# Selector logits with packed high and low weight halves in one stationary operand, and the final layer norm's last pass moved from the Vector engine to the Scalar engine

A Trainium2 kernel in raw Bass, reviewed for correctness before it was run.

## The reference

~~~python
import numpy as np
import jax
import jax.numpy as jnp
def _softmax(x, axis=-1):
    return jax.nn.softmax(x, axis=axis)
def _gelu(x):
    return jax.nn.gelu(x, approximate=True)
def _silu(x):
    return jax.nn.silu(x)
def _sigmoid(x):
    return jax.nn.sigmoid(x)
def _layernorm(x, axis=-1, eps=1e-05):
    m = jnp.mean(x, axis=axis, keepdims=True)
    v = jnp.var(x, axis=axis, keepdims=True)
    return (x - m) / jnp.sqrt(v + eps)
def _scatter_add(tgt, idx, src, axis=0):
    return tgt.at[idx].add(src)
def _segment_sum(src, seg, n):
    return jax.ops.segment_sum(src, seg, n)
kernel_name = 'mk_seq_postln_d1_jaxref_r4_360aa1'
def setup_inputs(seed: int=0):
    np.random.seed(seed)
    _w = jnp.asarray
    def _L0_attn_setup():
        import math
        import jax, jax.numpy as jnp
        import numpy as np
        EPS_SUM = 1e-07
        EPS_NORM = 1e-12
        def _l2norm(x, axis):
            n = jnp.sqrt(jnp.sum(x * x, axis=axis, keepdims=True))
            return x / jnp.maximum(n, EPS_NORM)
        key = jax.random.key(seed)
        ks = jax.random.split(key, 5)
        b, N, C = (4, 1024, 256)
        x = jax.random.normal(ks[0], (b, N, C), dtype=jnp.float32)
        Wqkv = jax.random.normal(ks[1], (C, 3 * C), dtype=jnp.float32) / math.sqrt(C)
        bqkv = jax.random.normal(ks[2], (3 * C,), dtype=jnp.float32) * 0.01
        Wln = jax.random.normal(ks[3], (C, C), dtype=jnp.float32) / math.sqrt(C)
        bln = jax.random.normal(ks[4], (C,), dtype=jnp.float32) * 0.01
        return {'x': x, 'Wqkv': Wqkv, 'bqkv': bqkv, 'Wln': Wln, 'bln': bln}
    _L0_attn_in = _L0_attn_setup()
    def _L0_ffn_setup():
        import jax, jax.numpy as jnp
        import numpy as np
        B, S, D = (4, 1024, 256)
        E, H = (16, 128)
        key = jax.random.key(seed)
        k0, k1, k2, k3 = jax.random.split(key, 4)
        std = 1.0 / np.sqrt(D)
        input_tensor = jax.random.normal(k0, (B, S, D), dtype=jnp.float32)
        expert_sel = jax.random.normal(k1, (E, D), dtype=jnp.float32) * std
        keys = jax.random.normal(k2, (E, D, H), dtype=jnp.float32) * std
        values = jax.random.normal(k3, (E, H, D), dtype=jnp.float32) * (1.0 / np.sqrt(E * H))
        return {'input_tensor': input_tensor, 'expert_sel': expert_sel, 'keys': keys, 'values': values}
    _L0_ffn_in = _L0_ffn_setup()
    _d = {'L0_attn_x': _L0_attn_in['x'], 'L0_attn_Wqkv': _L0_attn_in['Wqkv'], 'L0_attn_bqkv': _L0_attn_in['bqkv'], 'L0_attn_Wln': _L0_attn_in['Wln'], 'L0_attn_bln': _L0_attn_in['bln'], 'L0_ffn_expert_sel': _L0_ffn_in['expert_sel'], 'L0_ffn_keys': _L0_ffn_in['keys'], 'L0_ffn_values': _L0_ffn_in['values']}
    _x0 = _d['L0_attn_x']
    _d['L0_attn_x'] = jax.random.normal(jax.random.fold_in(jax.random.key(seed), 1), (8, 1024, 256), dtype=_x0.dtype)
    del _x0
    return _d
def reference(L0_attn_x, L0_attn_Wqkv, L0_attn_bqkv, L0_attn_Wln, L0_attn_bln, L0_ffn_expert_sel, L0_ffn_keys, L0_ffn_values):
    def _L0_attn_ref(x, Wqkv, bqkv, Wln, bln):
        import math
        import jax, jax.numpy as jnp
        import numpy as np
        EPS_SUM = 1e-07
        EPS_NORM = 1e-12
        def _l2norm(x, axis):
            n = jnp.sqrt(jnp.sum(x * x, axis=axis, keepdims=True))
            return x / jnp.maximum(n, EPS_NORM)
        b, N, C = x.shape
        qkv = x @ Wqkv + bqkv
        q, k, v = jnp.split(qkv, 3, axis=2)
        q = q - q.mean(axis=2, keepdims=True)
        k = k - k.mean(axis=2, keepdims=True)
        q2 = q * q
        k2 = k * k
        q2 = q2 / (q2.sum(axis=2, keepdims=True) + EPS_SUM)
        q2 = _l2norm(q2, axis=-1)
        k2 = k2 / (k2.sum(axis=2, keepdims=True) + EPS_SUM)
        k2 = _l2norm(k2, axis=-2)
        kv = jnp.einsum('bnc,bnd->bcd', k2, v)
        t2 = jnp.einsum('bnc,bcd->bnd', q2, kv) / math.sqrt(N)
        return (v + t2) @ Wln + bln
    def _L0_ffn_ref(input_tensor, expert_sel, keys, values):
        import jax, jax.numpy as jnp
        import numpy as np
        B, S, D = (4, 1024, 256)
        E, H = (16, 128)
        sel = jax.nn.sigmoid(jnp.einsum('bsd,ed->bse', input_tensor, expert_sel))
        scores = jax.nn.relu(jnp.einsum('bsd,edh->bseh', input_tensor, keys))
        out = jnp.einsum('bseh,ehv,bse->bsv', scores, values, sel)
        return out
    x = L0_attn_x
    x = _layernorm(x + _L0_attn_ref(x, L0_attn_Wqkv, L0_attn_bqkv, L0_attn_Wln, L0_attn_bln), axis=-1)
    x = _layernorm(x + _L0_ffn_ref(x, L0_ffn_expert_sel, L0_ffn_keys, L0_ffn_values), axis=-1)
    return x
_drawn_inputs = setup_inputs
def setup_inputs(seed=0):
    import zlib
    import numpy as np
    out = dict(_drawn_inputs(seed))
    spreads = {}
    factors = {'L0_attn_bln': 8.0}
    for name, (base, spread) in spreads.items():
        noise = np.random.default_rng([zlib.crc32(name.encode()), seed]).standard_normal(out[name].shape)
        drawn = base * np.exp(spread * noise) if base else spread * noise
        out[name] = jnp.asarray(drawn.astype(out[name].dtype))
    for name, factor in factors.items():
        out[name] = (out[name] * factor).astype(out[name].dtype)
    return out
~~~

## The kernel before

This version passed the check below.

Parts that the change does not touch are left out, as marked.

~~~python
from contextlib import ExitStack
import concourse.bass as bass
from concourse import mybir
F32 = mybir.dt.float32
F32R = mybir.dt.float32r
ALU = mybir.AluOpType
ACT = mybir.ActivationFunctionType
AX_X = mybir.AxisListType.X
P = 128
B, N, C = 8, 1024, 256
E, H = 16, 128
M = C // P
T = N // P
GT = 4
GN = GT * P
G = T // GT
STEPS = G * E
LAG = 1
EPS_SUM = 1e-7
EPS_NORM = 1e-12
EPS_LN = 1e-5
LIFT = 2.0 ** 20
WPIECES = 8
WPIECE = 2 * M * E * H // WPIECES
PLAN = {
    0: [("QT", 2)], 1: [("QT", 3)], 2: [("OT", 0)], 3: [("OT", 1), ("Y", 4)],
    4: [("Y", 5), ("XT", 4)], 5: [("Y", 6), ("XT", 5)], 6: [("Y", 7), ("XT", 6)],
    7: [("XT", 7), ("QK", 0)], 8: [("QK", 1)], 9: [("GG", 0), ("LG", 1)], 10: [("QK", 2), ("GG", 1)],
# ... lines 29 to 34 left out
RING_KINDS = ("QT", "Y", "XT", "LG", "OT", "KS", "KV")
SPLIT_XT = {4: 0, 8: 1}
SPLIT_X = {5: 0, 10: 1, 13: 2, 16: 3}
BIAS_X = {9: 0, 14: 1, 28: 2, 29: 3}
SCALE_Q = {19: (0,), 20: (1,), 21: (2, 3), 30: (4, 5), 31: (6, 7)}
FIRST_STEP = min(SPLIT_XT)
LAST_STEPS = 5
PIECE_STEPS = ((-1, 9), (-1, 12), (-1, 15), (-1, 17), (0, 1), (0, 3), (0, 5), (0, 7))
PIECE_LOADS = ((-1, 15), (-1, 16), (-1, 18), (-1, 19), (0, 2), (0, 3))
# ... lines 44 to 64 left out
RING = ring_uses()
RING_AT = {u[:4]: n for n, u in enumerate(RING)}
def build_program(nc, x, xT, wqk, wvT, wln, b_qk, b_v, b_ln, esel, keys, values, ident_in, out):
    with ExitStack() as ctx:
        def sb(name, shape, dt=F32):
            return ctx.enter_context(nc.sbuf_tensor(name, shape, dt))
        def bank(name):
            return ctx.enter_context(nc.psum_tensor(name, [P, 512], F32))
        def sem(name):
            return ctx.enter_context(nc.semaphore(name))
        keys_h, keys_l = sb("keys_h", [P, E, M, H], F32R), sb("keys_l", [P, E, M, H], F32R)
        vals_h, vals_l = sb("vals_h", [P, E, C], F32R), sb("vals_l", [P, E, C], F32R)
        wqk_h, wqk_l = sb("wqk_h", [P, M, 2 * C], F32R), sb("wqk_l", [P, M, 2 * C], F32R)
        wvl_h, wvl_l = sb("wvl_h", [P, M, C], F32R), sb("wvl_l", [P, M, C], F32R)
        esel_h, esel_l = sb("esel_h", [P, M, P], F32R), sb("esel_l", [P, M, P], F32R)
        qk_bias = sb("qk_bias", [P, 2 * C])
        bvl = sb("bvl", [P, C])
        out_bias = sb("out_bias", [P, C])
        ident = sb("ident", [P, P])
        ones = sb("ones", [P, P])
        eps_ln = sb("eps_ln", [P, 1])
        x_raw = sb("x_raw", [P, T, C])
        xT_raw = sb("xT_raw", [P, M, GN])
        xT_h, xT_l = sb("xT_h", [P, G, M, GN], F32R), sb("xT_l", [P, G, M, GN], F32R)
# ... lines 89 to 108 left out
        x1T_h, x1T_l = sb("x1T_h", [P, G, M, GN], F32R), sb("x1T_l", [P, G, M, GN], F32R)
        sel = sb("sel", [E, GN])
        sel_rows = sb("sel_rows", [P, E // 4, GN])
        sel_all = sb("sel_all", [P, 2, GN])
        gated = sb("gated", [P, GN])
        gated_h, gated_l = sb("gated_h", [P, 2, GN], F32R), sb("gated_l", [P, 2, GN], F32R)
        oT = sb("oT", [P, M, GN])
        z = sb("z", [P, 2, 2, C])
        z_stats, z_mv = sb("z_stats", [P, 2, 2, 6]), sb("z_mv", [P, 2, 2, 2])
        z_std, z_rstd = sb("z_std", [P, 2, 2]), sb("z_rstd", [P, 2, 2])
        w_stage = [oT[:].rearrange("p a n -> p (a n)"), z[:].rearrange("p a t c -> p (a t c)")]
        wqk_raw = x1[:, 0:4, :].rearrange("p (m a) c -> p m a c", m=M)
        wvT_raw, wln_raw = x1[:, 4:6, :], x1[:, 6:8, :]
        wqk_mean = sb("wqk_mean", [P, 6])
        bqk_raw = sel_all[:, 0].rearrange("p (a c) -> p a c", a=2)
        bln_raw = y[:, 1]
        bv_col = sb("bv_col", [P, M])
        bv_wide = y[:, 0].rearrange("p (m n) -> p m n", m=M)
        esel_raw = sb("esel_raw", [P, M, E])
# ... lines 128 to 144 left out
        (q_lifted, q_rooted, q_floored, q_max, q_scale_set, g_hi, g_lo, cols_summed, cols_copied,
         cols_rooted, cols_inverted, kv_projected, cols_scaled) = map(sem, (
             "q_lifted", "q_rooted", "q_floored", "q_max", "q_scale_set", "g_hi", "g_lo", "cols_summed",
             "cols_copied", "cols_rooted", "cols_inverted", "kv_projected", "cols_scaled"))
        kv_summed, kv_hi, kv_lo = map(sem, ("kv_summed", "kv_hi", "kv_lo"))
        q_scaled = sem("q_scaled")
        q_transposed, qT_hi, qT_lo = map(sem, ("q_transposed", "qT_hi", "qT_lo"))
        (y_projected, y_added, y_stated, y_aggregated, y_rooted, y_inverted, x1_made, x1_transposed,
         x1T_hi, x1T_lo) = map(sem, (
             "y_projected", "y_added", "y_stated", "y_aggregated", "y_rooted", "y_inverted", "x1_made",
             "x1_transposed", "x1T_hi", "x1T_lo"))
        logits_made, sel_made, rows_in = map(sem, ("logits_made", "sel_made", "rows_in"))
        sel_spread, up_made, gate_applied, gated_hi, gated_lo, down_made = map(sem, (
            "sel_spread", "up_made", "gate_applied", "gated_hi", "gated_lo", "down_made"))
        o_copied = sem("o_copied")
        (o_transposed, z_added, z_stated, z_aggregated, z_rooted, z_inverted, out_made) = map(sem, (
            "o_transposed", "z_added", "z_stated", "z_aggregated", "z_rooted", "z_inverted",
            "out_made"))
        stored = [sem("stored0"), sem("stored1")]
        stood = sem("stood")
        def tile(b, t):
            return b * T + (t + 1)
        def pair(b, p):
            return b * (T // 2) + (p + 1)
        def half(b, h):
            return b * G + (h + 1)
        def out_pair(it, goff, p):
            return it * (2 * G) + (goff * 2 + p + 1)
        def at_least(eng, sm, count):
# ... lines 174 to 179 left out
        def ring_place(it, s, kind, a):
            rep = it if isinstance(it, int) else 1
            n = RING_AT[(rep, s, kind, a)]
            if n < 2:
                return ring_bank[n % 2], None, 0
            pit, ps, pkind, pa, poff = RING[n - 2]
            b = it + (pit - rep) + poff
            if pkind == "OT":
                return ring_bank[n % 2], z_added, out_pair(it + (pit - rep), poff, pa)
            read = {"QT": lambda: (qT_lo, pair(b, pa)), "Y": lambda: (y_added, tile(b, pa)),
                    "XT": lambda: (x1T_lo, tile(b, pa)), "LG": lambda: (sel_made, half(b, pa)),
                    "KS": lambda: (cols_copied, b + 1), "KV": lambda: (kv_summed, b * M + M)}[pkind]()
            return (ring_bank[n % 2],) + read
        def ring_of(it, s, kind, a):
            rep = it if isinstance(it, int) else 1
            return ring_bank[RING_AT[(rep, s, kind, a)] % 2]
        def planned(it, s, kinds):
            return [(k, a, off) for k, a, off in stages(it if isinstance(it, int) else 1, s) if k in kinds]
        def has(it, off, lo=0):
            return not isinstance(it, int) or lo <= it + off < B
# ... lines 200 to 228 left out
        def _(sp):
# ... lines 230 to 245 left out
            def move_rows(it, off, g):
                stand_at(sp, sel_made, half(it + off, g))
                at_least(sp, sel_spread, (it + off) * STEPS + g * E)
                for j in range(4):
                    sp.dma_start(sel_rows[0:P:32, j], sel[j:E:4, :]).then_inc(rows_in, 16)
            sp.dma_start(xT_raw[:], xT[0, :, 0]).then_inc(xT_in, 16)
            sp.dma_start(wqk_raw, wqk).then_inc(w_qk_in, 16)
# ... lines 253 to 275 left out
                        store_pair(it, off, a)
            run(sp, step)
            for p in range(2):
                sp.wait_ge(stored[p], 16 * G * B)
        @block.gpsimd
        def _(pool):
            nc.gpsimd.memset(ones[:], 1.0).then_inc(constants_set, 1)
            nc.gpsimd.memset(eps_ln[:], EPS_LN).then_inc(constants_set, 1)
            nc.gpsimd.memset(esel_h[:].bitcast(F32), 0.0).then_inc(constants_set, 1)
            nc.gpsimd.memset(esel_l[:].bitcast(F32), 0.0).then_inc(constants_set, 1)
            def weights_lo(i):
                pool.wait_ge(piece_hi, i + 1)
                nc.gpsimd.tensor_tensor(piece(i, 1), w_stage[i % 2], piece(i, 0).bitcast(F32),
                                        ALU.subtract).then_inc(piece_lo, 1)
            for i in range(WPIECES):
                if PIECE_STEPS[i][0] < 0:
                    weights_lo(i)
            def spread_group(grp):
                pool.wait_ge(rows_in, grp * 64 + 64)
                for e in range(E):
                    stand_at(pool, gate_applied, grp * E + (e - 1))
# ... lines 297 to 309 left out
        def _(act):
            def copy(dst, src, **kw):
                return nc.scalar.activation(dst, src, ACT.Copy, **kw)
            def setup_hi():
                act.wait_ge(setup_dve, 3)
                copy(wqk_h[:], wqk_raw.rearrange("p m a c -> p m (a c)")).then_inc(setup_act, 1)
                act.wait_ge(setup_pe, 1)
                copy(wvl_h[:].rearrange("p m c -> p (m c)"), down_bank[0][:]).then_inc(setup_act, 1)
                act.wait_ge(constants_set, 4)
                act.wait_ge(small_in, 64)
                copy(esel_h[:, :, 0:E], esel_raw[:]).then_inc(setup_act, 1)
            def weights_hi(i):
                act.wait_ge(piece_in[i % 2], 16 * (i // 2 + 1))
                copy(piece(i, 0), w_stage[i % 2]).then_inc(piece_hi, 1)
            def split_hi(it, s):
                if s in SPLIT_XT and has(it, 1):
                    h = SPLIT_XT[s]
                    at_least(act, xT_in, (it + 1) * (16 * G) + 16 * (h + 1))
                    at_least(act, y_projected, tile(it, GT * h + GT - 1))
                    copy(xT_h[:, h], xT_raw[:]).then_inc(xT_hi, 1)
                if s in SPLIT_X and has(it, 1):
                    i = SPLIT_X[s]
                    at_least(act, x_in[i // 2], (it + 1) * 16 + 16)
                    at_least(act, g_added, tile(it + 1, 2 * i - 1))
                    copy(x_h[:], x_raw[:, 2 * i:2 * i + 2]).then_inc(x_hi, 1)
            def squares(b, t):
                n = tile(b, t)
# ... lines 337 to 347 left out
            def k_normalised_hi(b, t):
                n = tile(b, t)
                act.wait_ge(k_scaled, n)
                at_least(act, g_added, n - 2)
                at_least(act, kv_projected, b)
                copy(k2_h[:, t % 2], k2[:, t % 2], scale=k_scale[:, t % 2:t % 2 + 1]).then_inc(k_hi, 1)
                at_least(act, k4_summed, n - 1)
                nc.scalar.activation(k4[:], k2[:, t % 2], ACT.Square,
                                     scale=k_scale[:, t % 2:t % 2 + 1]).then_inc(k_fourth, 1)
            def early(it, s):
                for kind, t, off in planned(it, s - 1, ("QK", "KS")):
                    if kind == "QK":
                        k_normalised_hi(it + off, t)
                        if t == T - 1:
                            act.wait_ge(q_lifted, it + off + 1)
                            nc.scalar.activation(q_root[:], q4_lifted[:], ACT.Sqrt).then_inc(q_rooted, 1)
                    else:
                        act.wait_ge(cols_copied, it + off + 1)
                        nc.scalar.activation(col_norm[:], col_sums[:, 0:M], ACT.Sqrt).then_inc(cols_rooted, 1)
            def late(it, s):
                for kind, a, off in planned(it, s, ("QK", "GG", "KV", "QT", "Y", "XT", "LG", "OT")):
                    b = it + off
                    if kind == "QK":
                        squares(b, a)
                    elif kind == "GG" and a == T - 1:
                        act.wait_ge(g_added, tile(b, a))
                        copy(gT_h[:].rearrange("p m c -> p (m c)"), g_bank[:]).then_inc(g_hi, 1)
                    elif kind == "KV":
                        for m in range(M):
                            act.wait_ge(kv_summed, b * M + m + 1)
                            act.wait_ge(cols_scaled, b + 1)
                            at_least(act, y_projected, b * T)
                            copy(kvw_h[:, m], kvw[:, m], scale=col_scale[:, m, 0:1]).then_inc(kv_hi, 1)
                    elif kind == "QT":
                        act.wait_ge(q_transposed, pair(b, a))
                        at_least(act, y_projected, tile(b, 2 * a - 3))
                        copy(qT_h[:, a % 2].rearrange("p t m n -> p (t m n)"),
                             ring_of(it, s, kind, a)[:]).then_inc(qT_hi, 1)
                    elif kind == "Y":
                        act.wait_ge(y_aggregated, tile(b, a))
                        nc.scalar.activation(y_std[:, a % 2:a % 2 + 1], y_mv[:, a % 2, 1:2], ACT.Sqrt,
                                             bias=eps_ln[:]).then_inc(y_rooted, 1)
                    elif kind == "XT":
                        g, i = divmod(a, GT)
                        act.wait_ge(x1_transposed, tile(b, a))
                        at_least(act, up_made, (b - 1) * STEPS + (g + 1) * E)
                        copy(x1T_h[:, g, :, i * P:(i + 1) * P],
                             ring_of(it, s, kind, a)[:, 0:C].rearrange("p (m n) -> p m n", m=M)
                             ).then_inc(x1T_hi, 1)
                    elif kind == "LG":
                        act.wait_ge(logits_made, half(b, a))
                        at_least(act, rows_in, b * (64 * G) + 64 * a)
                        nc.scalar.activation(sel[:], ring_of(it, s, kind, a)[0:E, :],
                                             ACT.Sigmoid).then_inc(sel_made, 1)
                    elif kind == "OT":
                        n = out_pair(it, off, a)
                        act.wait_ge(z_aggregated, 2 * n)
                        nc.scalar.activation(z_std[:, a], z_mv[:, a, :, 1], ACT.Sqrt,
                                             bias=eps_ln[:]).then_inc(z_rooted, 1)
            def step(it, s):
                early(it, s)
                if step_exists(it, s):
                    f = step_no(it, s)
                    act.wait_ge(gate_applied, f + 1)
                    at_least(act, down_made, f - 1)
                    copy(gated_h[:, s % 2], gated[:]).then_inc(gated_hi, 1)
                late(it, s)
                split_hi(it, s)
# ... lines 416 to 419 left out
                if (s - LAG) % E == E - 1 and step_exists(it, s, LAG):
# ... lines 421 to 426 left out
                    for m in range(M):
                        copy(oT[:, m], down_bank[m][:]).then_inc(o_copied, 1)
            run(act, step)
        @block.vector
        def _(dve):
            V = nc.vector
            dve.wait_ge(w_qk_in, 16)
            dve.wait_ge(bias_in, 16)
            V.tensor_reduce(wqk_mean[:, 0:4], wqk_raw.rearrange("p m a c -> p (m a) c"), AX_X,
                            ALU.add).then_inc(setup_dve, 1)
            V.tensor_reduce(wqk_mean[:, 4:6], bqk_raw, AX_X, ALU.add).then_inc(setup_dve, 1)
            dve.wait_ge(setup_dve, 2)
            wqk_flat = wqk_raw.rearrange("p m a c -> p (m a) c")
            V.tensor_scalar(wqk_mean[:], wqk_mean[:], 1.0 / C, None, ALU.mult).then_inc(means_made, 1)
            dve.wait_ge(means_made, 1)
            for i in range(4):
                last = V.tensor_scalar(wqk_flat[:, i], wqk_flat[:, i], wqk_mean[:, i:i + 1], None, ALU.subtract)
            last.then_inc(setup_dve, 1)
            for a in range(2):
                last = V.tensor_scalar(qk_bias[:, a * C:(a + 1) * C], bqk_raw[:, a], wqk_mean[:, 4 + a:5 + a],
                                       None, ALU.subtract)
            last.then_inc(setup_dve, 1)
            def setup_qk():
                dve.wait_ge(setup_act, 1)
                V.tensor_tensor(wqk_l[:], wqk_raw.rearrange("p m a c -> p m (a c)"), wqk_h[:].bitcast(F32),
                                ALU.subtract).then_inc(setup_dve, 1)
                dve.wait_ge(small_in, 64)
                dve.wait_ge(constants_set, 4)
                for m in range(M):
                    last = V.tensor_scalar(bv_wide[:, m], ones[:], bv_col[:, m:m + 1], None, ALU.mult)
                last.then_inc(setup_dve, 1)
                dve.wait_ge(setup_act, 2)
                V.tensor_tensor(wvl_l[:].rearrange("p m c -> p (m c)"), down_bank[0][:],
                                wvl_h[:].bitcast(F32).rearrange("p m c -> p (m c)"),
                                ALU.subtract).then_inc(setup_dve, 1)
            def setup_rest():
                dve.wait_ge(setup_pe, 2)
                V.tensor_copy(bvl[:], down_bank[1][:, 0:C]).then_inc(setup_dve, 1)
                dve.wait_ge(setup_dve, 8)
                V.tensor_tensor(out_bias[:], bvl[:], bln_raw, ALU.add).then_inc(setup_dve, 1)
                dve.wait_ge(setup_act, 3)
                V.tensor_tensor(esel_l[:, :, 0:E], esel_raw[:], esel_h[:, :, 0:E].bitcast(F32),
                                ALU.subtract).then_inc(setup_dve, 1)
                dve.wait_ge(setup_dve, 10)
            def split_lo(it, s):
                if s - 1 in SPLIT_XT and has(it, 1):
                    h = SPLIT_XT[s - 1]
                    dve.wait_ge(xT_hi, half(it + 1, h))
                    V.tensor_tensor(xT_l[:, h], xT_raw[:], xT_h[:, h].bitcast(F32),
                                    ALU.subtract).then_inc(xT_lo, 1)
                if s - 1 in SPLIT_X and has(it, 1):
# ... lines 478 to 481 left out
                if s in BIAS_X and has(it, 1):
# ... lines 483 to 485 left out
                    V.tensor_tensor(pair_x, pair_x, out_bias[:].unsqueeze(1).broadcast_to((P, 2, C)),
                                    ALU.add).then_inc(x_biased, 1)
            def layer_norm(dst, src, mv, rstd):
                return V.tensor_scalar(dst, src, mv[:, 0:1], rstd, ALU.subtract, ALU.mult)
            def early(it, s):
                for kind, a, off in planned(it, s - 1, ("QK", "GG", "KS", "KV", "QT", "Y", "XT", "OT")):
                    b = it + off
                    if kind == "QK":
                        dve.wait_ge(k_squared, tile(b, a))
                        V.tensor_scalar(k_sum_eps[:, a % 2:a % 2 + 1], k_sum[:, a % 2:a % 2 + 1], EPS_SUM,
                                        None, ALU.add).then_inc(k_eps, 1)
                        dve.wait_ge(k_eps, tile(b, a))
                        V.reciprocal(k_scale[:, a % 2:a % 2 + 1],
                                     k_sum_eps[:, a % 2:a % 2 + 1]).then_inc(k_scaled, 1)
                        if a == T - 1:
# ... lines 501 to 503 left out
                            V.tensor_scalar(q_floor[:], q_sum[:], EPS_SUM, EPS_NORM * LIFT, ALU.add,
                                            ALU.mult).then_inc(q_floored, 1)
                    elif kind == "GG" and a == T - 1:
                        dve.wait_ge(g_hi, b + 1)
# ... lines 508 to 510 left out
                    elif kind == "KS":
# ... lines 512 to 514 left out
                        V.tensor_scalar(col_scale[:], col_scale[:], float(N) ** -0.5, None,
                                        ALU.mult).then_inc(cols_scaled, 1)
                    elif kind == "KV":
                        for m in range(M):
# ... lines 519 to 535 left out
                    elif kind == "XT":
                        g, i = divmod(a, GT)
                        dve.wait_ge(x1T_hi, tile(b, a))
                        V.tensor_tensor(x1T_l[:, g, :, i * P:(i + 1) * P],
                                        ring_of(it, s - 1, kind, a)[:, 0:C].rearrange("p (m n) -> p m n", m=M),
                                        x1T_h[:, g, :, i * P:(i + 1) * P].bitcast(F32),
                                        ALU.subtract).then_inc(x1T_lo, 1)
                    elif kind == "OT":
                        n = out_pair(it, off, a)
                        dve.wait_ge(z_rooted, n)
                        V.reciprocal(z_rstd[:, a], z_std[:, a]).then_inc(z_inverted, 1)
                        dve.wait_ge(z_inverted, n)
                        for i in range(2):
                            layer_norm(z[:, a, i], z[:, a, i], z_mv[:, a, i],
                                       z_rstd[:, a, i:i + 1]).then_inc(out_made, 1)
            def late(it, s):
                for kind, a, off in planned(it, s, ("QK",)):
                    dve.wait_ge(qk_projected, tile(it + off, a))
                    at_least(dve, q_fourth, tile(it + off, a) - 1)
                    V.tensor_tensor(qk[:], qk_bank[:], qk_bias[:], ALU.add).then_inc(qk_biased, 1)
                for kind, a, off in planned(it, s - 1, ("QK",)):
                    n = tile(it + off, a)
                    p = a % 2
                    dve.wait_ge(k_hi, n)
# ... lines 560 to 562 left out
                    if a == 0:
                        at_least(dve, cols_summed, it + off)
                        V.tensor_scalar(k2_total[:], k2[:, p], k_scale[:, p:p + 1], None,
                                        ALU.mult).then_inc(k_summed, 1)
                    else:
                        dve.wait_ge(k_summed, n - 1)
                        V.scalar_tensor_tensor(out=k2_total[:], in0=k2[:, p], scalar=k_scale[:, p:p + 1],
                                               in1=k2_total[:], op0=ALU.mult, op1=ALU.add).then_inc(k_summed, 1)
                    dve.wait_ge(k_fourth, n)
                    if a == 0:
                        V.tensor_copy(k4_total[:], k4[:]).then_inc(k4_summed, 1)
                    else:
                        dve.wait_ge(k4_summed, n - 1)
                        V.tensor_tensor(k4_total[:], k4_total[:], k4[:], ALU.add).then_inc(k4_summed, 1)
                    if a == T - 1:
                        b = it + off
                        dve.wait_ge(q_rooted, b + 1)
                        dve.wait_ge(q_floored, b + 1)
                        V.tensor_tensor(q_root[:], q_root[:], q_floor[:], ALU.max).then_inc(q_max, 1)
                        dve.wait_ge(q_max, b + 1)
                        V.reciprocal(q_scale[:], q_root[:]).then_inc(q_scale_set, 1)
                for kind, a, off in planned(it, s, ("KS", "KV", "Y", "OT")):
                    b = it + off
                    if kind == "KS":
                        dve.wait_ge(cols_summed, b + 1)
                        sums = ring_of(it, s, kind, a)
                        V.tensor_scalar(col_sums[:, 0:M].rearrange("p a b -> p (a b)"), sums[:, 0:2 * M],
                                        EPS_NORM ** 2, None, ALU.max)
                        V.tensor_copy(col_sums[:, M:2 * M].rearrange("p a b -> p (a b)"),
                                      sums[:, 2 * M:4 * M]).then_inc(cols_copied, 1)
                    elif kind == "KV":
                        dve.wait_ge(kv_projected, b + 1)
                        for m in range(M):
                            V.scalar_tensor_tensor(out=kvw[:, m], in0=bvl[:], scalar=col_sums[:, M + m, 0:1],
                                                   in1=ring_of(it, s, kind, a)[:, m * C:(m + 1) * C],
                                                   op0=ALU.mult, op1=ALU.add).then_inc(kv_summed, 1)
                    elif kind == "Y":
                        n = tile(b, a)
                        dve.wait_ge(y_projected, n)
                        dve.wait_ge(x_biased, pair(b, a // 2))
                        V.tensor_tensor(y[:, a % 2], ring_of(it, s, kind, a)[:, 0:C], x_raw[:, a],
                                        ALU.add).then_inc(y_added, 1)
                        dve.wait_ge(y_added, n)
                        V.bn_stats(y_stats[:, a % 2], y[:, a % 2]).then_inc(y_stated, 1)
                        stand_at(dve, y_stated, n)
                        V.bn_aggr(y_mv[:, a % 2], y_stats[:, a % 2]).then_inc(y_aggregated, 1)
                    elif kind == "OT":
                        n = out_pair(it, off, a)
                        t = GT * (off % G) + 2 * a
                        dve.wait_ge(o_transposed, n)
                        at_least(dve, stored[a], it * (16 * G) + off * 16)
                        if isinstance(it, int) and it == 0:
                            dve.wait_ge(piece_lo, WPIECES)
                        V.tensor_tensor(z[:, a].rearrange("p t c -> p (t c)"), ring_of(it, s, kind, a)[:],
                                        x1[:, t:t + 2].rearrange("p t c -> p (t c)"),
                                        ALU.add).then_inc(z_added, 1)
                        dve.wait_ge(z_added, n)
                        for i in range(2):
                            V.bn_stats(z_stats[:, a, i], z[:, a, i]).then_inc(z_stated, 1)
                        for i in range(2):
                            stand_at(dve, z_stated, 2 * n - 1 + i)
                            V.bn_aggr(z_mv[:, a, i], z_stats[:, a, i]).then_inc(z_aggregated, 1)
                if s in SCALE_Q and has(it, 1):
                    for t in SCALE_Q[s]:
                        dve.wait_ge(q_scale_set, it + 2)
                        V.tensor_scalar(q2[:, t], q2[:, t], q_scale[:, t:t + 1], LIFT, ALU.mult,
                                        ALU.mult).then_inc(q_scaled, 1)
            def step(it, s):
                early(it, s)
# ... lines 632 to 636 left out
                if step_exists(it, s):
# ... lines 638 to 641 left out
                    V.scalar_tensor_tensor(out=gated[:], in0=up_bank[s % 2][:], scalar=0.0,
                                           in1=sel_all[:, s % 2], op0=ALU.max,
                                           op1=ALU.mult).then_inc(gate_applied, 1)
                late(it, s)
                if step_exists(it, s):
# ... lines 647 to 651 left out
        def _(pe):
            mm = nc.tensor.matmul
            def product(dst, pairs, start, stop=True, **kw):
                n = 3 * len(pairs)
                i = 0
# ... lines 657 to 660 left out
                return last
            def both(hi, lo, *index):
                return hi[index], lo[index]
            pe.wait_ge(w_v_in, 16)
            pe.wait_ge(w_ln_in, 16)
            for c in range(M):
                for m in range(M):
                    last = mm(down_bank[0][:, c * C:(c + 1) * C], wvT_raw[:, m, c * P:(c + 1) * P], wln_raw[:, m],
                              start=(m == 0), stop=(m == M - 1))
            last.then_inc(setup_pe, 1)
            pe.wait_ge(setup_dve, 5)
            ALL = slice(None)
            def layer1(it, s):
                for kind, a, off in planned(it, s, ("QK", "GG", "KS", "KV", "QT", "Y", "XT", "LG", "OT")):
# ... lines 675 to 679 left out
                    if kind == "QK":
                        h, i = divmod(a, GT)
                        pe.wait_ge(xT_lo, half(b, h))
                        at_least(pe, qk_biased, tile(b, a) - 1)
                        product(qk_bank[:], [(both(xT_h, xT_l, ALL, h, m, slice(i * P, (i + 1) * P)),
                                              both(wqk_h, wqk_l, ALL, m, ALL)) for m in range(M)],
                                start=True).then_inc(qk_projected, 1)
                    elif kind == "GG":
                        pe.wait_ge(k_lo, tile(b, a))
# ... lines 689 to 691 left out
                        for m in range(M):
                            last = product(g_bank[:, m * C:(m + 1) * C],
# ... lines 694 to 696 left out
                                           skip_group_check=True)
                        last.then_inc(g_added, 1)
                    elif kind == "KS":
                        pe.wait_ge(k_summed, tile(b, T - 1))
                        pe.wait_ge(k4_summed, tile(b, T - 1))
                        for i, total in enumerate((k4_total, k2_total)):
                            for m in range(M):
                                j = 2 * (i * M + m)
                                last = mm(bk[:, j:j + 2], total[:, m * P:(m + 1) * P], ones[:, 0:2],
                                          start=True, stop=True)
                        last.then_inc(cols_summed, 1)
                    elif kind == "KV":
                        pe.wait_ge(g_lo, b + 1)
                        for c in range(M):
                            last = product(bk[:, c * C:(c + 1) * C],
                                           [(both(gT_h, gT_l, ALL, m, slice(c * P, (c + 1) * P)),
                                             both(wvl_h, wvl_l, ALL, m, ALL)) for m in range(M)], start=True)
                        last.then_inc(kv_projected, 1)
                    elif kind == "QT":
                        pe.wait_ge(q_scaled, tile(b, 2 * a + 1))
                        for i in range(2):
                            for m in range(M):
                                j = (i * M + m) * P
                                last = nc.tensor.transpose(bk[:, j:j + P], q2[:, 2 * a + i, m * P:(m + 1) * P],
                                                           ident[:])
                        last.then_inc(q_transposed, 1)
                    elif kind == "Y":
                        h, i = divmod(a, GT)
                        pe.wait_ge(qT_lo, pair(b, a // 2))
                        pe.wait_ge(kv_lo, b * M + M)
                        product(bk[:, 0:C],
                                [(both(xT_h, xT_l, ALL, h, m, slice(i * P, (i + 1) * P)),
                                  both(wvl_h, wvl_l, ALL, m, ALL)) for m in range(M)] +
                                [(both(qT_h, qT_l, ALL, (a // 2) % 2, a % 2, m, ALL),
                                  both(kvw_h, kvw_l, ALL, m, ALL)) for m in range(M)],
                                start=True).then_inc(y_projected, 1)
                    elif kind == "XT":
                        pe.wait_ge(x1_made, tile(b, a))
                        for m in range(M):
                            last = nc.tensor.transpose(bk[:, m * P:(m + 1) * P], x1[:, a, m * P:(m + 1) * P],
                                                       ident[:])
                        last.then_inc(x1_transposed, 1)
                    elif kind == "LG":
                        pe.wait_ge(x1T_lo, tile(b, GT * a + GT - 1))
                        product(bk[:], [(both(esel_h, esel_l, ALL, m, ALL), both(x1T_h, x1T_l, ALL, a, m, ALL))
                                        for m in range(M)], start=True).then_inc(logits_made, 1)
                    elif kind == "OT":
                        n = out_pair(it, off, a)
                        pe.wait_ge(o_copied, n - a - 1 + M)
                        for i in range(2):
                            for m in range(M):
                                j = (i * M + m) * P
                                t = 2 * a + i
                                last = nc.tensor.transpose(bk[:, j:j + P], oT[:, m, t * P:(t + 1) * P], ident[:])
                        last.then_inc(o_transposed, 1)
            def step(it, s):
                if step_exists(it, s):
                    g, e = divmod(s, E)
                    f = step_no(it, s)
                    if e == 0:
                        pe.wait_ge(x1T_lo, tile(it, GT * g + GT - 1))
                    if first_group(it, g) and e % (E // 4) == 0:
                        pe.wait_ge(piece_lo, 2 * (e // 4) + 1)
                    at_least(pe, gate_applied, f - 1)
                    product(up_bank[s % 2][:], [(both(keys_h, keys_l, ALL, e, m, ALL),
                                                 both(x1T_h, x1T_l, ALL, g, m, ALL)) for m in range(M)],
                            start=True).then_inc(up_made, 1)
                layer1(it, s)
                if it_is(it, s, 7):
                    pe.wait_ge(setup_dve, 6)
                    for m in range(M):
                        last = mm(down_bank[1][:, 0:C], bv_wide[:, m], wln_raw[:, m], start=(m == 0),
                                  stop=(m == M - 1))
                    last.then_inc(setup_pe, 1)
                if it_is(it, s, 20):
                    pe.wait_ge(setup_dve, 10)
                if step_exists(it, s, LAG):
# ... lines 774 to 781 left out
                    for c in range(M):
                        r = (s - LAG) % 2
                        last = product(down_bank[c][:], [(both(vals_h, vals_l, ALL, e, slice(c * P, (c + 1) * P)),
                                                          both(gated_h, gated_l, ALL, r, ALL))],
                                       start=(e == 0), stop=(e == E - 1))
                    last.then_inc(down_made, 1)
            run(pe, step)
def kernel(**inputs):
# ... lines 790 to 815 left out
    aps = [nc.dram_tensor("in_" + name, a.shape, mybir.dt.from_np(a.dtype), kind="ExternalInput").ap()
           for name, a in arrays.items()]
    out = nc.dram_tensor("out", (B, N, C), F32, kind="ExternalOutput").ap()
# ... lines 819 to 822 left out
~~~

## The change

The selector uses only 16 of its 128 stationary columns, so the low half of the selector weights is placed in columns 32 to 47 beside the high half. One matmul by the high half of `x1T` then gives two of the three product terms, which cuts the logit group from six matmuls to four. The Scalar engine brings the low rows down, the Vector engine adds the two row blocks, and the sigmoid runs in place one step later. The last normalisation also moves from the Vector engine to the Scalar engine as `Identity` with scale `z_rstd` and bias `z_shift = -mean * rstd`.

~~~diff
--- before.py
+++ after.py
@@ -15,8 +15,9 @@
 GN = GT * P
 G = T // GT
 STEPS = G * E
 LAG = 1
+LOW = 32
 EPS_SUM = 1e-7
 EPS_NORM = 1e-12
 EPS_LN = 1e-5
 LIFT = 2.0 ** 20
@@ -75,9 +76,9 @@
         keys_h, keys_l = sb("keys_h", [P, E, M, H], F32R), sb("keys_l", [P, E, M, H], F32R)
         vals_h, vals_l = sb("vals_h", [P, E, C], F32R), sb("vals_l", [P, E, C], F32R)
         wqk_h, wqk_l = sb("wqk_h", [P, M, 2 * C], F32R), sb("wqk_l", [P, M, 2 * C], F32R)
         wvl_h, wvl_l = sb("wvl_h", [P, M, C], F32R), sb("wvl_l", [P, M, C], F32R)
-        esel_h, esel_l = sb("esel_h", [P, M, P], F32R), sb("esel_l", [P, M, P], F32R)
+        esel_h, esel_hl = sb("esel_h", [P, M, P], F32R), sb("esel_hl", [P, M, P], F32R)
         qk_bias = sb("qk_bias", [P, 2 * C])
         bvl = sb("bvl", [P, C])
         out_bias = sb("out_bias", [P, C])
         ident = sb("ident", [P, P])
@@ -114,9 +115,9 @@
         gated_h, gated_l = sb("gated_h", [P, 2, GN], F32R), sb("gated_l", [P, 2, GN], F32R)
         oT = sb("oT", [P, M, GN])
         z = sb("z", [P, 2, 2, C])
         z_stats, z_mv = sb("z_stats", [P, 2, 2, 6]), sb("z_mv", [P, 2, 2, 2])
-        z_std, z_rstd = sb("z_std", [P, 2, 2]), sb("z_rstd", [P, 2, 2])
+        z_std, z_rstd, z_shift = (sb(n, [P, 2, 2]) for n in ("z_std", "z_rstd", "z_shift"))
         w_stage = [oT[:].rearrange("p a n -> p (a n)"), z[:].rearrange("p a t c -> p (a t c)")]
         wqk_raw = x1[:, 0:4, :].rearrange("p (m a) c -> p m a c", m=M)
         wvT_raw, wln_raw = x1[:, 4:6, :], x1[:, 6:8, :]
         wqk_mean = sb("wqk_mean", [P, 6])
@@ -152,15 +153,16 @@
         (y_projected, y_added, y_stated, y_aggregated, y_rooted, y_inverted, x1_made, x1_transposed,
          x1T_hi, x1T_lo) = map(sem, (
              "y_projected", "y_added", "y_stated", "y_aggregated", "y_rooted", "y_inverted", "x1_made",
              "x1_transposed", "x1T_hi", "x1T_lo"))
-        logits_made, sel_made, rows_in = map(sem, ("logits_made", "sel_made", "rows_in"))
+        logits_made, logits_low, logits_summed, sel_made, rows_in = map(sem, (
+            "logits_made", "logits_low", "logits_summed", "sel_made", "rows_in"))
         sel_spread, up_made, gate_applied, gated_hi, gated_lo, down_made = map(sem, (
             "sel_spread", "up_made", "gate_applied", "gated_hi", "gated_lo", "down_made"))
         o_copied = sem("o_copied")
-        (o_transposed, z_added, z_stated, z_aggregated, z_rooted, z_inverted, out_made) = map(sem, (
+        (o_transposed, z_added, z_stated, z_aggregated, z_rooted, z_inverted, z_shift_made, out_made) = map(sem, (
             "o_transposed", "z_added", "z_stated", "z_aggregated", "z_rooted", "z_inverted",
-            "out_made"))
+            "z_shift_made", "out_made"))
         stored = [sem("stored0"), sem("stored1")]
         stood = sem("stood")
         def tile(b, t):
             return b * T + (t + 1)
@@ -186,9 +188,9 @@
             b = it + (pit - rep) + poff
             if pkind == "OT":
                 return ring_bank[n % 2], z_added, out_pair(it + (pit - rep), poff, pa)
             read = {"QT": lambda: (qT_lo, pair(b, pa)), "Y": lambda: (y_added, tile(b, pa)),
-                    "XT": lambda: (x1T_lo, tile(b, pa)), "LG": lambda: (sel_made, half(b, pa)),
+                    "XT": lambda: (x1T_lo, tile(b, pa)), "LG": lambda: (logits_summed, half(b, pa)),
                     "KS": lambda: (cols_copied, b + 1), "KV": lambda: (kv_summed, b * M + M)}[pkind]()
             return (ring_bank[n % 2],) + read
         def ring_of(it, s, kind, a):
             rep = it if isinstance(it, int) else 1
@@ -281,9 +283,9 @@
         def _(pool):
             nc.gpsimd.memset(ones[:], 1.0).then_inc(constants_set, 1)
             nc.gpsimd.memset(eps_ln[:], EPS_LN).then_inc(constants_set, 1)
             nc.gpsimd.memset(esel_h[:].bitcast(F32), 0.0).then_inc(constants_set, 1)
-            nc.gpsimd.memset(esel_l[:].bitcast(F32), 0.0).then_inc(constants_set, 1)
+            nc.gpsimd.memset(esel_hl[:].bitcast(F32), 0.0).then_inc(constants_set, 1)
             def weights_lo(i):
                 pool.wait_ge(piece_hi, i + 1)
                 nc.gpsimd.tensor_tensor(piece(i, 1), w_stage[i % 2], piece(i, 0).bitcast(F32),
                                         ALU.subtract).then_inc(piece_lo, 1)
@@ -316,8 +318,9 @@
                 act.wait_ge(setup_pe, 1)
                 copy(wvl_h[:].rearrange("p m c -> p (m c)"), down_bank[0][:]).then_inc(setup_act, 1)
                 act.wait_ge(constants_set, 4)
                 act.wait_ge(small_in, 64)
+                copy(esel_hl[:, :, 0:E], esel_raw[:])
                 copy(esel_h[:, :, 0:E], esel_raw[:]).then_inc(setup_act, 1)
             def weights_hi(i):
                 act.wait_ge(piece_in[i % 2], 16 * (i // 2 + 1))
                 copy(piece(i, 0), w_stage[i % 2]).then_inc(piece_hi, 1)
@@ -354,18 +357,27 @@
                 at_least(act, k4_summed, n - 1)
                 nc.scalar.activation(k4[:], k2[:, t % 2], ACT.Square,
                                      scale=k_scale[:, t % 2:t % 2 + 1]).then_inc(k_fourth, 1)
             def early(it, s):
-                for kind, t, off in planned(it, s - 1, ("QK", "KS")):
-                    if kind == "QK":
+                for kind, t, off in planned(it, s - 1, ("QK", "KS", "LG")):
+                    if kind == "LG":
+                        act.wait_ge(logits_summed, half(it + off, t))
+                        nc.scalar.activation(sel[:], sel[:], ACT.Sigmoid).then_inc(sel_made, 1)
+                    elif kind == "QK":
                         k_normalised_hi(it + off, t)
                         if t == T - 1:
                             act.wait_ge(q_lifted, it + off + 1)
                             nc.scalar.activation(q_root[:], q4_lifted[:], ACT.Sqrt).then_inc(q_rooted, 1)
                     else:
                         act.wait_ge(cols_copied, it + off + 1)
                         nc.scalar.activation(col_norm[:], col_sums[:, 0:M], ACT.Sqrt).then_inc(cols_rooted, 1)
             def late(it, s):
+                for kind, a, off in planned(it, s - 1, ("OT",)):
+                    n = out_pair(it, off, a)
+                    act.wait_ge(z_shift_made, n)
+                    for i in range(2):
+                        nc.scalar.activation(z[:, a, i], z[:, a, i], ACT.Identity, bias=z_shift[:, a, i:i + 1],
+                                             scale=z_rstd[:, a, i:i + 1]).then_inc(out_made, 1)
                 for kind, a, off in planned(it, s, ("QK", "GG", "KV", "QT", "Y", "XT", "LG", "OT")):
                     b = it + off
                     if kind == "QK":
                         squares(b, a)
@@ -396,10 +408,9 @@
                              ).then_inc(x1T_hi, 1)
                     elif kind == "LG":
                         act.wait_ge(logits_made, half(b, a))
                         at_least(act, rows_in, b * (64 * G) + 64 * a)
-                        nc.scalar.activation(sel[:], ring_of(it, s, kind, a)[0:E, :],
-                                             ACT.Sigmoid).then_inc(sel_made, 1)
+                        copy(sel[:], ring_of(it, s, kind, a)[LOW:LOW + E, :]).then_inc(logits_low, 1)
                     elif kind == "OT":
                         n = out_pair(it, off, a)
                         act.wait_ge(z_aggregated, 2 * n)
                         nc.scalar.activation(z_std[:, a], z_mv[:, a, :, 1], ACT.Sqrt,
@@ -464,9 +475,9 @@
                 V.tensor_copy(bvl[:], down_bank[1][:, 0:C]).then_inc(setup_dve, 1)
                 dve.wait_ge(setup_dve, 8)
                 V.tensor_tensor(out_bias[:], bvl[:], bln_raw, ALU.add).then_inc(setup_dve, 1)
                 dve.wait_ge(setup_act, 3)
-                V.tensor_tensor(esel_l[:, :, 0:E], esel_raw[:], esel_h[:, :, 0:E].bitcast(F32),
+                V.tensor_tensor(esel_hl[:, :, LOW:LOW + E], esel_raw[:], esel_h[:, :, 0:E].bitcast(F32),
                                 ALU.subtract).then_inc(setup_dve, 1)
                 dve.wait_ge(setup_dve, 10)
             def split_lo(it, s):
                 if s - 1 in SPLIT_XT and has(it, 1):
@@ -544,11 +555,11 @@
                         n = out_pair(it, off, a)
                         dve.wait_ge(z_rooted, n)
                         V.reciprocal(z_rstd[:, a], z_std[:, a]).then_inc(z_inverted, 1)
                         dve.wait_ge(z_inverted, n)
-                        for i in range(2):
-                            layer_norm(z[:, a, i], z[:, a, i], z_mv[:, a, i],
-                                       z_rstd[:, a, i:i + 1]).then_inc(out_made, 1)
+                        V.scalar_tensor_tensor(out=z_shift[:, a], in0=z_mv[:, a, :, 0], scalar=-1.0,
+                                               in1=z_rstd[:, a], op0=ALU.mult, op1=ALU.mult
+                                               ).then_inc(z_shift_made, 1)
             def late(it, s):
                 for kind, a, off in planned(it, s, ("QK",)):
                     dve.wait_ge(qk_projected, tile(it + off, a))
                     at_least(dve, q_fourth, tile(it + off, a) - 1)
@@ -580,9 +591,9 @@
                         dve.wait_ge(q_floored, b + 1)
                         V.tensor_tensor(q_root[:], q_root[:], q_floor[:], ALU.max).then_inc(q_max, 1)
                         dve.wait_ge(q_max, b + 1)
                         V.reciprocal(q_scale[:], q_root[:]).then_inc(q_scale_set, 1)
-                for kind, a, off in planned(it, s, ("KS", "KV", "Y", "OT")):
+                for kind, a, off in planned(it, s, ("KS", "KV", "Y", "LG", "OT")):
                     b = it + off
                     if kind == "KS":
                         dve.wait_ge(cols_summed, b + 1)
                         sums = ring_of(it, s, kind, a)
@@ -595,8 +606,12 @@
                         for m in range(M):
                             V.scalar_tensor_tensor(out=kvw[:, m], in0=bvl[:], scalar=col_sums[:, M + m, 0:1],
                                                    in1=ring_of(it, s, kind, a)[:, m * C:(m + 1) * C],
                                                    op0=ALU.mult, op1=ALU.add).then_inc(kv_summed, 1)
+                    elif kind == "LG":
+                        dve.wait_ge(logits_low, half(b, a))
+                        V.tensor_tensor(sel[:], ring_of(it, s, kind, a)[0:E, :], sel[:],
+                                        ALU.add).then_inc(logits_summed, 1)
                     elif kind == "Y":
                         n = tile(b, a)
                         dve.wait_ge(y_projected, n)
                         dve.wait_ge(x_biased, pair(b, a // 2))
@@ -737,10 +752,12 @@
                                                        ident[:])
                         last.then_inc(x1_transposed, 1)
                     elif kind == "LG":
                         pe.wait_ge(x1T_lo, tile(b, GT * a + GT - 1))
-                        product(bk[:], [(both(esel_h, esel_l, ALL, m, ALL), both(x1T_h, x1T_l, ALL, a, m, ALL))
-                                        for m in range(M)], start=True).then_inc(logits_made, 1)
+                        for m in range(M):
+                            mm(bk[:], esel_hl[:, m], x1T_h[:, a, m], start=(m == 0), stop=False)
+                            last = mm(bk[:], esel_h[:, m], x1T_l[:, a, m], start=False, stop=(m == M - 1))
+                        last.then_inc(logits_made, 1)
                     elif kind == "OT":
                         n = out_pair(it, off, a)
                         pe.wait_ge(o_copied, n - a - 1 + M)
                         for i in range(2):
~~~

## The check

The check is the build for the chip, then a run in the instruction-level simulator with its race detector on. The run must end, and the outputs must be finite and agree with the reference within bounds. The ways it can end:

A. it passes
B. a data race: two accesses to the same memory (SBUF, PSUM or DRAM) that nothing orders, a PSUM bank conflict among them
C. a semaphore race: a wait that different increments can meet, or an increment or clear that is not ordered with a wait and can change what the wait sees
D. deadlock or hang: instructions wait on each other for ever, whether the build finds the cycle, the simulator stops, or the run times out
E. NaN or inf turns up in an output or on the way
F. wrong values: finite, but they differ from the reference by more than the check allows
G. a read of memory that was never written or still holds another tile's data, or an access out of bounds
H. the build refuses the kernel: no space, an operand or instruction that the hardware rules do not allow, or a check of the builder such as low-precision accumulation
I. the chip stops the program with an error

## The review, before the run

**Logit arithmetic.** Rows 0–15 of the bank receive `esel_hl[:, m]` × `x1T_h`, which is high·high, plus `esel_h` × `x1T_l`. Rows 32–47 receive low·high, plus zero from the cleared columns of `esel_h`. Their sum is the three terms that `product` formed before. All four matmuls write the whole `bk[:]`; only m=0 has `start`, and only the last has `stop`.

**`esel_hl` set-up.** Pool clears the whole tensor, and ACT waits for `constants_set` 4 before its copies. The first copy has no increment, but the next ACT copy raises `setup_act` to 3. That relies on in-order completion, as the DVE set-up loops with `last.then_inc` do. DVE fills columns 32–47 after `setup_act` 3, and PE waits for `setup_dve` 10. The increment count is unchanged.

**`sel`.**
- The ACT copy waits for `rows_in` at `b * (64 * G) + 64 * a`, so every earlier row DMA has finished reading.
- The DVE add waits for `logits_low`, the sigmoid waits for `logits_summed`, and SP waits for `sel_made`.
- Each semaphore has one producer and one increment per half, and `half` rises by one each time.

**Ring bank.** ACT reads partitions 32–47, then DVE reads 0–15, ordered by `logits_low`. PE reuses the bank after `logits_summed`, which implies both reads. `XT` already has this shape, with an ACT read, a DVE read and a release on `x1T_lo`. No two engines are in the bank together.

**Operand rules.** The ACT input starts at partition 32 and its output at 0, both quadrant starts. The DVE add has one PSUM and one SBUF input.

**Deadlock around LG.**
- At step 9, DVE late waits for ACT late, which waits for `logits_made`.
- PE needs `k_lo` of tile 0 (DVE late 8) and `x1T_lo` of tile 7 (DVE early 8). Both are earlier.
- ACT's gate copy needs `gate_applied`, which DVE issues before late.
- ACT early 10 waits for DVE late 9, which needs nothing from ACT step 10.
- The sigmoid of LG 0 runs in early of the next step, ahead of ACT's gate wait. The row-move and spread chain can therefore run.
- A cycle would need a ring use two places after LG, followed by a QK, in one step. The visible plan has none.

**Final norm.**
- DVE early waits for `z_rooted`, makes `z_rstd`, waits for `z_inverted`, then writes `z_shift` as (mean · −1) · rstd over [P, 2].
- There is one increment per pair. `out_pair` gives 1, 2 for batch 0 group 0, and 3, 4 through offset −1 in the next trip.
- ACT waits for `z_shift_made` n and makes two `out_made` increments, as DVE did.
- Reads of `z` by `bn_stats` precede this through `z_aggregated` and `z_rooted`.

**Reuse of `z`, `z_rstd`, `z_shift`.** The next `z_added` in a slot waits for `stored[a]`, which follows the store and therefore the ACT pass. The next reciprocal and shift come later still.

**SP blocking.** `out_made` now comes from ACT late at step s+1 instead of DVE early. ACT late precedes `split_hi`, so a load queued behind a store can still issue before ACT needs it. The final trip runs steps 0–4. OT 1 is at step 3, so its pass runs at step 4.

**Numerics.** `Identity` computes scale·in + bias in fp32, as the Trainium skill's ScalarE page says. The row mean is small, so cancellation is harmless. Sigmoid and square root are unchanged.

**Space.** `z_shift` adds 16 bytes per partition, `esel_hl` replaces an equal tensor, and there are three more semaphores. SBUF is rather full.

The least trusted place is the LG hand-off from ACT late to DVE late to the next ACT early. Part of the plan and the SP step are not shown, so a wait cycle there cannot be wholly excluded.

A 86%, B 4%, C 1%, D 4%, E 1%, F 2%, G 0.5%, H 1%, I 0.5%

Forecast: A

## The result

The version passed the check.

## Why

The version passed with the race detector on. There is no run with a part left out, so each "would have" below is reasoning and not run.

**Three terms from four matmuls.** The first matmul of each `m` uses `esel_hl`, with high weights in columns 0–15 and low weights in 32–47. The second uses `esel_h`, whose columns 32–47 hold the zeros of Pool's memset. Rows 32–47 therefore gain low·high and nothing else, and rows 0–15 gain high·high and high·low. Only `start=(m == 0)` on the first matmul opens the group. The Trainium skill's PSUM page says that a starting matmul clears the written-bits of the bank. A second `start` on the `esel_h` matmul at m=0 would therefore have made it overwrite the products already there.

**The ring bank.** ACT reads `[LOW:LOW + E, :]` and raises `logits_low`. DVE waits for it, reads `[0:E, :]` and raises `logits_summed`. `ring_place` now releases the bank on `(logits_summed, half(b, pa))`, after both reads. A release on `logits_low` would have let PE write over rows DVE was still reading. The old `sel_made` would also have come after both reads, only later; whether that later release could close a wait cycle was not tried.

**`sel`, written three times per half.** The copy waits for `rows_in` at `b * (64 * G) + 64 * a`. Four DMAs of 16 make 64 per half, so all earlier reads of `sel` are over. The add waits for `logits_low`, the sigmoid for `logits_summed`, and the row DMAs for `sel_made`. Each of the three counts rises once per half. Letting the row DMAs wait for `logits_summed` could have moved raw logits.

**The new step order.** The bank's release moved from ACT late to DVE late, which first serves `QK` of the same step and finishes `QK` of the step before. Step 9 is `("GG", 0), ("LG", 1)`, with no `QK`; the QK 1 of step 8 that DVE late 9 finishes first waits for `k_hi` and `k_fourth`, which come from ACT early 9. GG 0 rests on QK 0 of step 7, whose DVE work ends in late 8. LG 1 rests on XT 7 of step 7, whose low half comes in DVE early 8. ACT early 10 then waits only for DVE late 9. The step of LG 0 is not printed; the passing run covers it.

**The final norm.** DVE waits for `z_rooted` and `z_inverted` before it writes `z_shift`, so `z_shift_made` covers `z`, `z_rstd` and `z_shift` together. ACT raises `out_made` twice per pair, as DVE did. `out_pair` gives 1 and 2 for batch 0 group 0, then 3 and 4 as `1 * 4 - 2 + 1` and one more. The next `z_added` in slot `a` waits for `stored[a]`, which protects `z`. The reciprocal and shift of that slot come later on DVE, so the scale and bias are safe as well. That step rests on the store following `out_made`, on lines left out above. A last plan step without a following step would have lost ACT's pass; `LAST_STEPS = 5` gives step 4 after OT 1 at step 3.

**Numerics.** `rstd * z - mean * rstd` equals the old form except for rounding, which grows with |mean|/std. `z` adds an expert sum to `x1`, a normalised row of mean near zero, so the ratio should stay small. No measured margin is shown.

**Not settled.** The set-up copy into `esel_hl` has no increment. Its completion is inferred from the next ACT copy's `.then_inc(setup_act, 1)`. The passing run raised no complaint, but no semaphore of its own backs it.

## On a chip

A simulator pass does not show that the un-incremented `esel_hl` copy has landed on silicon when `setup_act` reaches 3; the code assumes in-order completion there, while the Trainium skill's ScalarE page says that back-to-back activations overlap. The fp32r rounding of the split weights and the error of `Identity` with pointer scale and bias were also not run on a chip, and nothing shown measures them for this kernel.

## The review in hindsight

The forecast was right. What decided it was following each resource to its new last reader: "PE reuses the bank after `logits_summed`, which implies both reads", and for the norm that the next `z_added` waits for `stored[a]`, "which follows the store and therefore the ACT pass".

The step-by-step trace of step 9 was the most useful part. It noticed that the hand-off now runs ACT late, DVE late, next ACT early. It also stated a shape that would close a cycle: a ring use two places after LG, followed by a `QK`, in one step. Leaving 4% on a deadlock was fair, since the full plan is not printed.

One line was asserted rather than worked: "The row mean is small, so cancellation is harmless." The reason was available in the code, since `z` is built from `x1`, which a layer norm has just centred. The passing check is consistent with the conclusion.

## What to carry to other kernels

When a second engine joins the readers of a shared PSUM bank, order the readers among themselves (two engines in one bank and quadrant at once collide, reads included), move the bank's release to the last reader, then redo the step-order trace, because the new releaser may serve other work first. When two operands are packed into one stationary tile, check that the unused columns of every matmul in the group are written zeros and that only the first matmul starts the group. When a pass moves to another engine, check that its increments per item are unchanged and that the reuse of every operand, scale and bias tiles included, waits for that engine.
